# A change to a kernel

A Trainium2 kernel in Tile for eight cores. Each change is traced through the code before it is run; then its result is given, and at the end why.

## The inputs

From the reference program:

~~~python
kernel_name = 'mk_seq_postln_d1_jaxref_r4_d93ed7'
~~~

The reference program's inputs, by name, type and shape, before any split over the cores:

~~~text
L0_attn_x: bfloat16 [2, 2048, 256]
L0_attn_w_dw: bfloat16 [256, 3]
L0_attn_w_pw: bfloat16 [256, 256]
L0_attn_w_qkv: bfloat16 [768, 256]
L0_attn_w_o: bfloat16 [256, 256]
L0_attn_w_gate: bfloat16 [256, 256]
L0_attn_b_gate: bfloat16 [256]
L0_attn_ln_g: bfloat16 [256]
L0_attn_ln_b: bfloat16 [256]
L0_attn_w_moe_gate: bfloat16 [4, 256]
L0_attn_w1: bfloat16 [4, 1024, 256]
L0_attn_b1: bfloat16 [4, 1024]
L0_attn_w2: bfloat16 [4, 256, 1024]
L0_attn_b2: bfloat16 [4, 256]
L0_ffn_W_router: bfloat16 [256, 8]
L0_ffn_b_router: bfloat16 [8]
L0_ffn_W1: bfloat16 [8, 256, 1024]
L0_ffn_b1: bfloat16 [8, 1024]
L0_ffn_W2: bfloat16 [8, 1024, 256]
L0_ffn_b2: bfloat16 [8, 256]
~~~

## The kernel

This version passes the check below. Parts that the changes do not touch are left out, as marked.

~~~python
import numpy as np
import ml_dtypes
import concourse.bass as bass
from concourse import mybir
from concourse.libnrt import PhysicalAddress, logical_to_physical_core_id
from concourse.kernels.custom_comms.operand import get_peer_info
BF = mybir.dt.bfloat16
F32 = mybir.dt.float32
I32 = mybir.dt.int32
U32 = mybir.dt.uint32
ACT = mybir.ActivationFunctionType
ALU = mybir.AluOpType
AX = mybir.AxisListType
ENGT = mybir.EngineType
NOSYNC = mybir.DependencyInfo(mybir.DependencyClass.NoSync, mybir.DependencyReason.DATA)
ALL8 = [list(range(8))]
NPBF = ml_dtypes.bfloat16
T = 512
NB = 4
D = 256
HB = 2
HT = 256
def input_shard_spec():
    return {
        "L0_attn_w1": (("core_a", "core_b"), "hbm", None),
        "L0_attn_w2": (("core_a", "core_b"), None, "hbm"),
    }
def _tables():
# ... lines 29 to 35 left out
    cs = np.zeros((4, 128, 2, T), np.float32)
# ... lines 37 to 44 left out
    ident = np.eye(128)
# ... lines 46 to 51 left out
    con1 = np.concatenate(
        [np.tile(causal, (1, 4)), np.tile((causal - 1) * 1e30, (1, 4)), bd, bd], axis=1
# ... lines 54 to 65 left out
    even = ((d // 16) % 2 == 0).astype(np.float32)
# ... lines 67 to 76 left out
def _peer(arm, q):
    ph = logical_to_physical_core_id(arm.logical - arm.logical % 8 + q, arm.node_id_4)
    return PhysicalAddress.from_phys(ph, node_id=arm.node_id_4)
def _engines(src, dst):
    return bin(get_peer_info(src, dst).peer_dma_mask).count("1")
def kernel(tc, ins, outs):
    from contextlib import ExitStack
    with ExitStack() as es:
        _body(tc, ins, outs, es)
def _body(tc, ins, outs, es):
    from contextlib import ExitStack
    nc = tc.nc
    V, S, G, PE = nc.vector, nc.scalar, nc.gpsimd, nc.tensor
# ... lines 90 to 99 left out
    def ct(shape, dt, name, tag=None):
        return cp.tile(shape, dt, name=name, tag=tag or name)
    def wt(shape, dt, name, tag=None, bufs=2):
        return wk.tile(shape, dt, name=name, tag=tag or name, bufs=bufs)
    def pmm(shape, dt=F32):
        return ps.tile(shape, dt, name="mm", tag="mm", bufs=3)
    turns = {"tr": 0, "acc": 0}
    def pone(name, i, shape, dt=F32):
        return ps.tile(shape, dt, name=name + str(i), tag=name + str(i), bufs=1)
    def ptr(shape, dt=BF):
        turns["tr"] ^= 1
        return pone("tr", turns["tr"], shape, dt)
    def pacc(shape, dt=F32):
        turns["acc"] ^= 1
        return pone("acc", turns["acc"], shape, dt)
    def pfa(shape, dt=F32):
        return ps.tile(shape, dt, name="fa", tag="fa", bufs=1)
    def behind(m, first):
        tc.add_manual_dep(m.ins, first.ins.name, NOSYNC, reason="first write of the bank")
# ... lines 119 to 122 left out
    x_tok = ct([128, NB, D], BF, "x_tok")
    nc.sync.dma_start(out=x_tok[:], in_=x[bass.ds(pid * T, T), :].rearrange("(b p) d -> p b d", p=128))
    wpn = ct([128, 2, D], BF, "wpn")
    nc.scalar.dma_start(out=wpn[:], in_=ins["L0_attn_w_pw"].rearrange("(b p) d -> p b d", p=128))
    wdw = ct([128, 2, 3], BF, "wdw")
    nc.gpsimd.dma_start(out=wdw[:], in_=ins["L0_attn_w_dw"].rearrange("(k p) j -> p k j", p=128))
    x_h = ct([3, D], BF, "x_h")
    nc.sync.dma_start(out=x_h[:], in_=x[bass.ds((pid * T + 4093) % 4096, 3), :])
    wqn = ct([128, 6, D], BF, "wqn", "wqn")
    nc.scalar.dma_start(out=wqn[:], in_=ins["L0_attn_w_qkv"].rearrange("(b p) d -> p b d", p=128))
    pc = ct([128, 12], F32, "pc")
    nc.sync.dma_start(out=pc[:], in_=pc_d[bass.ds(pid * 128, 128), :])
    w1s = ct([128, 4, D], BF, "w1s")
    nc.sync.dma_start(out=w1s[:], in_=ins["L0_attn_w1"].rearrange("a (b p) d -> p (a b) d", p=128))
    cs = ct([128, 2, T], BF, "cs")
    nc.sync.dma_start(out=cs[:].rearrange("p a t -> p (a t)"), in_=cs_d[bass.ds((pid % 4) * 128, 128), :])
    w2s = ct([128, 2, 512], BF, "w2s")
    nc.sync.dma_start(out=w2s[:], in_=ins["L0_attn_w2"].rearrange("a (k p) f -> p (a k) f", p=128))
    con1 = ct([128, 1296], BF, "con1")
    nc.sync.dma_start(out=con1[:], in_=con1_d[:, :])
    won = ct([128, 2, D], BF, "won")
    nc.sync.dma_start(out=won[:], in_=ins["L0_attn_w_o"].rearrange("(b p) d -> p b d", p=128))
    wgn = ct([128, 2, D], BF, "wgn")
    nc.sync.dma_start(out=wgn[:], in_=ins["L0_attn_w_gate"].rearrange("(b p) d -> p b d", p=128))
    bg = ct([128, D], BF, "bg")
    G.memset(bg[:], 0.0)
    nc.sync.dma_start(out=bg[0:1, :], in_=ins["L0_attn_b_gate"].rearrange("(a d) -> a d", a=1))
    vr = ct([128, 128], BF, "vr")
    G.memset(vr[:], 0.0)
    nc.sync.dma_start(out=vr[112:114, :], in_=ins["L0_attn_ln_g"].rearrange("(f p) -> f p", p=128))
    nc.sync.dma_start(out=vr[114:116, :], in_=ins["L0_attn_ln_b"].rearrange("(f p) -> f p", p=128))
    nc.sync.dma_start(out=vr[0:32, :], in_=ins["L0_attn_b1"].rearrange("e (f p) -> (e f) p", p=128))
    nc.sync.dma_start(out=vr[32:96, :], in_=ins["L0_ffn_b1"].rearrange("e (f p) -> (e f) p", p=128))
    nc.sync.dma_start(out=vr[116:124, :], in_=ins["L0_attn_w_moe_gate"].rearrange("e (f p) -> (e f) p", p=128))
    b2a = ct([128, D], BF, "b2a")
    G.memset(b2a[:], 0.0)
    nc.sync.dma_start(out=b2a[0:4, :], in_=ins["L0_attn_b2"][:, :])
    b2f = ct([128, D], BF, "b2f")
    G.memset(b2f[:], 0.0)
    nc.sync.dma_start(out=b2f[0:8, :], in_=ins["L0_ffn_b2"][:, :])
    con2 = ct([128, 928], BF, "con2")
    nc.sync.dma_start(out=con2[:], in_=con2_d[:, :])
    conf = ct([128, 136], F32, "conf")
    nc.sync.dma_start(out=conf[:], in_=conf_d[:, :])
    wr_b = ct([128, 2, 8], BF, "wr_b")
    nc.sync.dma_start(out=wr_b[:], in_=ins["L0_ffn_W_router"].rearrange("(k p) e -> p k e", p=128))
    br_b = ct([128, 8], BF, "br_b")
    nc.sync.dma_start(out=br_b[:], in_=ins["L0_ffn_b_router"].rearrange("(a d) -> a d", a=1).to_broadcast([128, 8]))
    ident = idt[:, 0:128]
    rot = idt[:, 128:256]
    cmask = con1[:, 0:512]
# ... lines 174 to 183 left out
    hm0, hm1 = pc[:, 0:1], pc[:, 1:2]
    even, odd = pc[:, 2:3], pc[:, 3:4]
    rmask = pc[:, 4:12]
    zbf = ct([128, 512], BF, "zbf")
# ... lines 188 to 194 left out
    wdf = ct([128, 2, 3], F32, "wdf")
    wpd = ct([128, 3, 2, D], BF, "wpd")
    wqT = ct([128, 2, 768], BF, "wqT", "wqT")
    wrT = ct([128, 2, 512], BF, "wrT")
    xT = ct([128, 2, 515], BF, "xT", "xT")
    x1T = ct([128, 2, 513], BF, "x1T")
    wsh = ct([128, 2, 1024], BF, "wsh")
    W8a = ct([128, 8, 1024], BF, "W8a")
    W8b = ct([128, 8, 1024], BF, "W8b")
    qT = ct([128, 2, T], BF, "qT", "qT")
    kT = ct([128, 2, T], BF, "kT")
    kTm = ct([128, 2, 2, T], BF, "kTm", "kTm")
    kt = ct([128, NB, D], BF, "kt", "kt")
    snd = ct([128, 34], F32, "snd")
    rcv = ct([128, 8, 34], F32, "rcv")
    woT = ct([128, 2, D], BF, "woT")
    wgT = ct([128, 2, D], BF, "wgT")
    vc = ct([128, 128], F32, "vc")
    wmg = ct([128, 2, 4], BF, "wmg")
    wr = ct([128, 2, 8], F32, "wr")
    br = ct([128, 8], F32, "br")
    wheel = [0]
    def bank(shape, dt=F32):
        wheel[0] += 1
        return (pmm, pmm, pmm, ptr, ptr, pfa)[wheel[0] % 6](shape, dt)
    def keep(n, w=None):
        w = w or pfa([128, 512])
        for _ in range(n):
            PE.matmul(w[:], zbf[:, 0:128], zbf[:], start=True, stop=True)
    warm = wt([128, 1], F32, "warm")
    S.activation(warm[:], nhalf[:, 0:1], ACT.Exp)
    keep(10)
    V.tensor_copy(wdf[:], wdw[:])
    pw = [ptr([128, 2, 128]) for _ in range(2)]
    for k in range(2):
        for b in range(2):
            PE.transpose(pw[k][:, b, :], wpn[:, b, k * 128 : k * 128 + 128], ident)
    px = [pmm([128, NB, 128], BF) for _ in range(2)]
    for k in range(2):
        for b in range(NB):
            PE.transpose(px[k][:, b, :], x_tok[:, b, k * 128 : k * 128 + 128], ident)
    ph = pmm([128, 2, 4], BF)
    for k in range(2):
        PE.transpose(ph[:, k, 0:3], x_h[0:3, k * 128 : k * 128 + 128], ident[0:3, 0:3])
    for j in range(3):
        V.tensor_scalar(wpd[:, j, 0, :], pw[0][:].rearrange("p b t -> p (b t)"), wdf[:, 0, j : j + 1], None, ALU.mult)
        S.activation(wpd[:, j, 1, :], pw[1][:].rearrange("p b t -> p (b t)"), ACT.Copy, scale=wdf[:, 1, j : j + 1])
    V.tensor_copy(xT[:, 0, 3:515], px[0][:].rearrange("p b t -> p (b t)"))
    S.copy(xT[:, 1, 3:515], px[1][:].rearrange("p b t -> p (b t)"))
    V.tensor_scalar(xT[:, :, 0:3], ph[:, :, 0:3], hm0, None, ALU.mult)
    def qkw(which, mat, tp):
        lo = which * 2
        for k in range(2):
            for b in range(2):
                PE.matmul(tp[:, k, b, :], wqn[:, lo + b, k * 128 : k * 128 + 128], mat, start=True, stop=True)
        return tp
    def qkw_e(which, dst, tp, eng):
        lo = which * 2
        eng(dst[:, :, lo * 128 : lo * 128 + 256], tp[:].rearrange("p k b t -> p k (b t)"))
    def sq(name, i):
        return pone(name, i, [128, 2, 2, 128])
    keep(3)
    k0 = qkw(1, ident, sq("acc", 0))
    k1 = qkw(1, rot, sq("acc", 1))
    qkw_e(1, wqT, k0, V.tensor_copy)
    qkw_e(1, wrT, k1, S.copy)
    v0 = qkw(2, ident, pfa([128, 2, 2, 128]))
    qkw_e(2, wqT, v0, V.tensor_copy)
    def share(i, tp):
        for h in range(2):
            for u in range(4):
                if i == 0:
                    src = w1s[:, u, h * 128 : h * 128 + 128]
                else:
                    fb, k = divmod(h * 4 + u, 2)
                    src = w2s[:, k, fb * 128 : fb * 128 + 128]
                PE.transpose(tp[h][:, u * 128 : u * 128 + 128], src, ident)
    def share_send(i):
        dst = (W8a, W8b)[i]
        with tc.collective(replica_groups=ALL8, shared_outs=[dst[:]], sems=1) as cc:
            inc = cc.remote_dma_broadcast_einops(dst[:], wsh[:, i, :], remote_sem=cc.sems[0], repeat="R p f -> S p R f")
            cc.wait_inc(cc.sems[0], inc, acquire=[dst[:]])
    def conv(c0, n, m):
        p_ = pmm([128, 257])
        for k in range(2):
            for j in range(3):
                PE.matmul(p_[:, 0:n], wpd[:, j, k, m * 128 : m * 128 + 128], xT[:, k, c0 + j : c0 + j + n], start=(k == 0 and j == 0), stop=False)
        PE.matmul(p_[:, 0:n], ident, xT[:, m, c0 + 2 : c0 + 2 + n], start=False, stop=True)
        (S.copy if m == 0 else V.tensor_copy)(x1T[:, m, c0 : c0 + n], p_[:, 0:n])
    conv(0, 257, 0)
    q0 = qkw(0, ident, sq("tr", 0))
    q1 = qkw(0, rot, sq("tr", 1))
    qkw_e(0, wqT, q0, V.tensor_copy)
    qkw_e(0, wrT, q1, S.copy)
    conv(0, 257, 1)
    s0 = [pone("acc", h, [128, 512], BF) for h in range(2)]
    share(0, s0)
    V.tensor_copy(wsh[:, 0, 0:512], s0[0][:])
    S.copy(wsh[:, 0, 512:1024], s0[1][:])
    share_send(0)
    conv(257, 256, 0)
    conv(257, 256, 1)
    def proj(which, c, mat, p_):
        off = which * 256 + c * 128
        for k in range(2):
            PE.matmul(p_[:], mat[:, k, off : off + 128], x1T[:, k, 1:513], start=(k == 0), stop=(k == 1))
        return p_
    def rope_t0(R, c):
        R["t0", c] = wt([128, T], BF, "rp0", None, 4)
        V.tensor_tensor(R["t0", c][:], R["p", c, 0][:], cs[:, 0, :], ALU.mult)
    def rope_p1(R, c):
        R["p1", c] = wt([128, T], BF, "rp1", None, 3)
        S.copy(R["p1", c][:], R["p", c, 1][:])
    def rope_z(R, c):
        t1 = wt([128, T], BF, "rpt")
        V.tensor_tensor(t1[:], R["p1", c][:], cs[:, 1, :], ALU.mult)
        z = wt([128, T], BF, "rpz")
        V.tensor_tensor(z[:], R["t0", c][:], t1[:], ALU.add)
        zm = wt([128, T], BF, "rpm")
        V.tensor_scalar(zm[:], z[:], 0.0, None, ALU.min)
        R["r", c] = wt([128, T], BF, "rpp")
        S.activation(R["r", c][:], z[:], ACT.Relu)
        R["e", c] = wt([128, T], BF, "rpe")
        S.activation(R["e", c][:], zm[:], ACT.Exp)
    def rope_phi(R, c, dst):
        V.tensor_tensor(dst[:, c, :], R["r", c][:], R["e", c][:], ALU.add)
    K_, Q_ = {}, {}
    K_["p", 0, 1] = proj(1, 0, wrT, pmm([128, T]))
    K_["p", 0, 0] = proj(1, 0, wqT, pmm([128, T]))
    K_["p", 1, 1] = proj(1, 1, wrT, pmm([128, T]))
    K_["p", 1, 0] = proj(1, 1, wqT, pone("acc", 1, [128, T]))
    pv = []
    for h in range(2):
        p_ = pone("tr", h, [128, 2, D])
        for i in range(2):
            b = h * 2 + i
            for k in range(2):
                PE.matmul(p_[:, i, :], x1T[:, k, 1 + b * 128 : 129 + b * 128], wqT[:, k, 512:768], start=(k == 0), stop=(k == 1))
        pv.append(p_)
    rope_p1(K_, 0)
    rope_t0(K_, 0)
    rope_p1(K_, 1)
    Q_["p", 0, 1] = proj(0, 0, wrT, pmm([128, T]))
    Q_["p", 0, 0] = proj(0, 0, wqT, pmm([128, T]))
    Q_["p", 1, 1] = proj(0, 1, wrT, pmm([128, T]))
    Q_["p", 1, 0] = proj(0, 1, wqT, pone("acc", 0, [128, T]))
    rope_z(K_, 0)
    rope_t0(K_, 1)
    rope_z(K_, 1)
    rope_phi(K_, 0, kT)
    for c in range(2):
        S.copy(va[:, c * 2 : c * 2 + 2, :, 0:16], pv[c][:].rearrange("p b (h m) -> p b h m", m=16))
    rope_t0(Q_, 0)
    rope_p1(Q_, 0)
    rope_phi(K_, 1, kT)
    s1 = [pfa([128, 512], BF), pone("acc", 1, [128, 512], BF)]
    share(1, s1)
    h1c = wt([128, 2], F32, "h1c")
    V.tensor_scalar(h1c[:], x1T[:, :, 0], hm0, None, ALU.mult)
    V.scalar_tensor_tensor(x1T[:, :, 0], x1T[:, :, 1], hm1, h1c[:], ALU.mult, ALU.add)
    rope_p1(Q_, 1)
    dT = ct([128, 2, T], BF, "dT", "w1s")
    tk = [pone("tr", h, [128, 2, 2, 128], BF) for h in range(2)]
    for h in range(2):
        for i in range(2):
            for c in range(2):
                PE.transpose(tk[h][:, i, c, :], kT[:, c, (h * 2 + i) * 128 : (h * 2 + i) * 128 + 128], ident)
    V.tensor_copy(kt[:, 0:2].rearrange("p b d -> p (b d)"), tk[0][:].rearrange("p b c t -> p (b c t)"))
    S.copy(kt[:, 2:4].rearrange("p b d -> p (b d)"), tk[1][:].rearrange("p b c t -> p (b c t)"))
    for c in range(2):
        G.tensor_scalar(kTm[:, 1, c, :], kT[:, c, :], odd, None, ALU.mult)
    G.tensor_tensor(dT[:], x1T[:, :, 1:513], x1T[:, :, 0:512], ALU.subtract)
    def state(n, p_):
        for c in range(2):
            for b in range(n):
                PE.matmul(p_[:, c, :], kt[:, b, c * 128 : c * 128 + 128], va[:, b, c * 8 : c * 8 + 8, :].rearrange("p h m -> p (h m)"), start=(b == 0), stop=(b == n - 1))
        return p_
    p_ = state(NB, pone("tr", 0, [128, 2, 136]))
    rope_z(Q_, 0)
    stm = wt([128, 272], F32, "stm", bufs=1)
    V.tensor_tensor(stm[:], p_[:].rearrange("p c f -> p (c f)"), bd2, ALU.mult)
    rope_t0(Q_, 1)
    V.tensor_reduce(snd[:].rearrange("p (c m) -> p c m", c=2), stm[:].rearrange("p (c h m) -> p c m h", c=2, m=17), AX.X, ALU.add)
    with tc.collective(replica_groups=ALL8, shared_outs=[rcv[:]], sems=1) as cc:
        inc = cc.remote_dma_broadcast_einops(rcv[:], snd[:], remote_sem=cc.sems[0], repeat="R p f -> S p R f")
        cc.wait_inc(cc.sems[0], inc, acquire=[rcv[:]])
    sl = ct([128, 3, 272], BF, "sl", "wqn")
    def prefix(j, p_):
        state(j + 1, p_)
        V.tensor_tensor(sl[:, j, :], p_[:].rearrange("p c f -> p (c f)"), bd2, ALU.mult)
    rope_z(Q_, 1)
    for c in range(2):
        S.activation(kTm[:, 0, c, :], kT[:, c, :], ACT.Copy, scale=even)
    rope_phi(Q_, 0, qT)
    S.copy(wsh[:, 1, 0:512], s1[0][:])
    S.copy(wsh[:, 1, 512:1024], s1[1][:])
    share_send(1)
    wT = [pone("tr", 1, [128, 2, 2, 128], BF), pone("acc", 1, [128, 2, 2, 128], BF)]
    for src, tp in ((wgn, wT[0]), (won, wT[1])):
        for k in range(2):
            for b in range(2):
                PE.transpose(tp[:, k, b, :], src[:, b, k * 128 : k * 128 + 128], ident)
    rope_phi(Q_, 1, qT)
    prefix(0, pone("tr", 0, [128, 2, 136]))
    for tp, dst, sc in ((wT[0], wgT, 1.0), (wT[1], woT, 0.5)):
        S.activation(dst[:].rearrange("p k e -> p (k e)"), tp[:].rearrange("p k b t -> p (k b t)"), ACT.Copy, scale=sc)
    keep(6)
    gate = ct([128, NB, D], BF, "gate", "w2s")
    def gates_(h):
        p_ = pfa([128, 2, D])
        for i in range(2):
            b = h * 2 + i
            for k in range(2):
                PE.matmul(p_[:, i, :], dT[:, k, b * 128 : b * 128 + 128], wgT[:, k, :], start=(k == 0), stop=False)
            PE.matmul(p_[:, i, :], ones_r0, bg[:], start=False, stop=True)
        S.activation(gate[:, h * 2 : h * 2 + 2, :].rearrange("p b d -> p (b d)"), p_[:].rearrange("p b d -> p (b d)"), ACT.Tanh, scale=0.5)
    x2 = ct([128, NB, D], F32, "x2")
    tp = pone("tr", 1, [128, 128], BF)
    PE.transpose(tp[:], vr[:], ident)
    S.copy(vc[:], tp[:])
    S.copy(wmg[:], tp[:, 116:124].rearrange("p (e k) -> p k e", k=2))
    G.tensor_copy(wr[:], wr_b[:])
    G.tensor_copy(br[:], br_b[:])
    hT = ct([128, 2, T], BF, "hT", "xT")
    gw = ct([128, NB, 4], F32, "gw")
    acc = ct([128, NB, D], F32, "acc")
    gwp = ct([128, NB, 128], BF, "gwp")
    G.memset(gwp[:].rearrange("p b e -> p (b e)"), 0.0)
    def rstd(mv, n):
        rs = wt([128, n], F32, "brs%d" % n)
        V.tensor_scalar(rs[:], mv, 1e-5, None, ALU.add)
        G.tensor_tensor(rs[:], rs[:], nhalf[:, 0:n], ALU.pow)
        return rs
    def stats(mv, src):
        st = wt([128, 6], F32, "bst")
        V.bn_stats(st[:], src)
        V.bn_aggr(mv, st[:])
    A = {}
    def hold(n):
        for _ in range(n):
            yield
    def blk(b):
        return slice(b * 128, b * 128 + 128)
    def scores(b, groups, bank, soft):
        bs = blk(b)
        if ("sT", b) not in A:
            A["sT", b] = wt([128, 4, 512], BF, "sT", "st4", 4)
        sT = A["sT", b]
        P_ = {i: bank([128, 4, 128], F32) for i in groups}
        for i in groups:
            if i in soft:
                PE.matmul(P_[i][:].rearrange("p a t -> p (a t)"), ident, negm, start=True, stop=False, skip_group_check=True)
        for i in groups:
            for c in range(2):
                for j in range(2):
                    PE.matmul(P_[i][:, c * 2 + j, :], kTm[32 * i : 32 * i + 32, j, c, bs], qT[32 * i : 32 * i + 32, c, bs], start=i not in soft, stop=True, skip_group_check=True)
        for i in groups:
            p_ = P_[i][:].rearrange("p a t -> p (a t)")
            if i in soft:
                S.activation(sT[:, i, :], p_, ACT.Relu)
            else:
                V.tensor_tensor(sT[:, i, :], p_, cmask, ALU.mult)
    sp = ct([128, 272], BF, "sp")
    def before():
        rw = wt([128, 8, 34], F32, "stm", bufs=1)
        V.tensor_tensor(rw[:], rcv[:], rmask.unsqueeze(2).to_broadcast([128, 8, 34]), ALU.mult)
        pre = wt([128, 34], F32, "pre")
        V.tensor_reduce(pre[:], rw[:].rearrange("p r m -> p m r"), AX.X, ALU.add)
        for c in range(2):
            V.tensor_tensor(
                sp[:, c * 136 : c * 136 + 136].rearrange("p (h m) -> p h m", m=17),
                bd2[:, 0:136].rearrange("p (h m) -> p h m", m=17),
                pre[:, c * 17 : c * 17 + 17].unsqueeze(1).to_broadcast([128, 8, 17]),
                ALU.mult,
            )
    w1f = ct([128, 16, 1024], BF, "w1f")
    w2f = ct([128, 64, D], BF, "w2f")
    G.tensor_copy(w1f[0:1, :, 0], W8b[0:1, 7, 0:16])
    G.tensor_copy(w2f[0:1, 0:64:8, 0], W8b[0:1, 6, 0:8])
    for e in range(8):
        nc.sync.dma_start(out=w1f[:, e * 2 : e * 2 + 2, :], in_=ins["L0_ffn_W1"][e].rearrange("(k p) f -> p k f", p=128))
        nc.sync.dma_start(out=w2f[:, e * 8 : e * 8 + 8, :], in_=ins["L0_ffn_W2"][e].rearrange("(b p) d -> p b d", p=128))
    def values(b, bank):
        bs = blk(b)
        sT = A["sT", b]
        av = bank([128, 272], F32)
        first = PE.matmul(av[:], ident, zbf[:, 0:272], start=True, stop=False, skip_group_check=True)
        if b > 0:
            for c in range(2):
                PE.matmul(av[:, c * 136 : c * 136 + 136], qT[:, c, bs], sl[:, b - 1, c * 136 : c * 136 + 136], start=False, stop=False, skip_group_check=True)
        for i in range(4):
            for c in range(2):
                for j in range(2):
                    h = c * 8 + i * 2 + j
                    PE.matmul(av[:, h * 17 : h * 17 + 17], sT[:, i, (c * 2 + j) * 128 : (c * 2 + j) * 128 + 128], va[:, b, h, :], start=False, stop=False, skip_group_check=True)
        for c in range(2):
            PE.matmul(av[:, c * 136 : c * 136 + 136], qT[:, c, bs], sp[:, c * 136 : c * 136 + 136], start=False, stop=(c == 1), skip_group_check=True)
        A["av", b] = av
    def divide(b):
        avv = A["av", b][:].rearrange("p (h m) -> p h m", m=17)
        rd = wt([128, 16], F32, "rd")
        V.tensor_scalar(rd[:], avv[:, :, 16], 1e-6, None, ALU.add)
        V.reciprocal(rd[:], rd[:])
        at = wt([128, 16, 16], BF, "at")
        V.tensor_tensor(at[:], avv[:, :, 0:16], rd[:].unsqueeze(2).to_broadcast([128, 16, 16]), ALU.mult)
        A["at", b] = at
    def turn_at(b):
        at = A["at", b]
        tp = ptr([128, 2, 128])
        for k in range(2):
            PE.transpose(tp[:, k, :], at[:].rearrange("p h m -> p (h m)")[:, k * 128 : k * 128 + 128], ident)
        A["ap", b] = tp
    def turned_at(b, copy):
        aT = wt([128, 2, 128], BF, "aT")
        copy(aT[:], A["ap", b][:])
        A["aT", b] = aT
    def project(b, bank):
        aT = A["aT", b]
        po = bank([128, 2, D], F32)
        for k in range(2):
            PE.matmul(po[:, 1, k * 128 : k * 128 + 128], x1T[:, k, 1 + b * 128 : 129 + b * 128], ident, start=True, stop=True, skip_group_check=True)
        for k in range(2):
            PE.matmul(po[:, 0, :], aT[:, k, :], woT[:, k, :], start=(k == 0), stop=(k == 1), skip_group_check=True)
        A["po", b] = po
    def residual(hf, part):
        b0 = hf * HB
        if part == 0:
            A["go"] = [wt([128, D], F32, "go", "rpz") for _ in range(2)]
            A["mv", hf] = wt([128, 2, 2], F32, "bmv")
            A["st"] = [wt([128, 6], F32, "bst") for _ in range(2)]
        for i in range(2):
            b = b0 + i
            po, go, st = A["po", b], A["go"][i], A["st"][i]
            if part == 0:
                V.scalar_tensor_tensor(go[:], gate[:, b, :], 1.0, po[:, 0, :], ALU.add, ALU.mult)
            elif part == 1:
                V.tensor_tensor(x2[:, b, :], go[:], po[:, 1, :], ALU.add)
            elif part == 2:
                V.bn_stats(st[:], x2[:, b, :])
            else:
                V.bn_aggr(A["mv", hf][:, i, :], st[:])
    def scale(hf):
        mv = A["mv", hf]
        rs = rstd(mv[:, :, 1], 2)
        nb = wt([128, 2], F32, "nb")
        V.scalar_tensor_tensor(nb[:], mv[:, :, 0], -1.0, rs[:], ALU.mult, ALU.mult)
        A["rs", hf], A["nb", hf] = rs, nb
    def hidden(b, eng):
        hf, i = divmod(b, 2)
        rs, nb = A["rs", hf], A["nb", hf]
        xh = wt([128, D], BF, "xh")
        if eng is S:
            S.activation(xh[:], x2[:, b, :], ACT.Identity, bias=nb[:, i : i + 1], scale=rs[:, i : i + 1])
        else:
            V.tensor_scalar(xh[:], x2[:, b, :], rs[:, i : i + 1], nb[:, i : i + 1], ALU.mult, ALU.add)
        A["xh", b] = xh
    def hidden_t(b):
        xh = A["xh", b]
        tp = ptr([128, 2, 128])
        for k in range(2):
            PE.transpose(tp[:, k, :], xh[:, k * 128 : k * 128 + 128], ident)
        A["xp", b] = tp
    def hidden_e(b, eng):
        bs, tp = blk(b), A["xp", b]
        for k in range(2):
            if eng is S:
                S.activation(hT[:, k, bs], tp[:, k, :], ACT.Identity, bias=vc[:, 114 + k : 115 + k], scale=vc[:, 112 + k : 113 + k])
            else:
                V.tensor_scalar(hT[:, k, bs], tp[:, k, :], vc[:, 112 + k : 113 + k], vc[:, 114 + k : 115 + k], ALU.mult, ALU.add)
    def gating(hf):
        b0 = hf * HB
        bb = slice(b0, b0 + 2)
        lp = pfa([128, 2, 4], F32)
        for i in range(2):
            for k in range(2):
                PE.matmul(lp[:, i, :], hT[:, k, (b0 + i) * 128 : (b0 + i) * 128 + 128], wmg[:, k, :], start=(k == 0), stop=(k == 1))
        yield
        mx = wt([128, 2], F32, "mx")
        V.tensor_reduce(mx[:], lp[:], AX.X, ALU.max)
        lg = wt([128, 2, 4], F32, "lg")
        V.tensor_tensor(lg[:], lp[:], mx[:].unsqueeze(2).to_broadcast([128, 2, 4]), ALU.subtract)
        yield from hold(3)
        th = wt([128, 2, 4], F32, "th")
        S.activation(th[:], lg[:], ACT.Tanh, scale=0.5)
        yield from hold(2)
        de = wt([128, 2, 4], F32, "de")
        V.tensor_scalar(de[:], th[:], -1.0, 1.0, ALU.mult, ALU.add)
        V.reciprocal(de[:], de[:])
        ex = wt([128, 2, 4], F32, "ex")
        V.scalar_tensor_tensor(ex[:], th[:], 1.0, de[:], ALU.add, ALU.mult)
        yield
        sm = wt([128, 2], F32, "sm")
        V.tensor_reduce(sm[:], ex[:], AX.X, ALU.add)
        V.reciprocal(sm[:], sm[:])
        V.tensor_tensor(gw[:, bb, :], ex[:], sm[:].unsqueeze(2).to_broadcast([128, 2, 4]), ALU.mult)
        V.tensor_copy(gwp[:, bb, 0:4], gw[:, bb, :])
        yield from hold(8)
        tp = pfa([128, 2, 128], BF)
        for i in range(2):
            PE.transpose(tp[:, i, :], gwp[:, b0 + i, :], ident)
        yield
        gT = wt([128, 2, 128], BF, "gT")
        V.tensor_copy(gT[:], tp[:])
        yield from hold(4)
        p_ = pfa([128, 2, D])
        for i in range(2):
            PE.matmul(p_[:, i, :], gT[:, i, :], b2a[:], start=True, stop=False)
            PE.matmul(p_[:, i, :], ident, x_tok[:, b0 + i, :], start=False, stop=True)
        yield
        for i in range(2):
            V.tensor_tensor(acc[:, b0 + i, :], p_[:, i, :], x2[:, b0 + i, :], ALU.add)
            yield
    def tail():
        prefix(2, ptr([128, 2, 136], F32))
        yield
        scores(3, (0, 1), ptr, ())
        yield from hold(7)
        scores(3, (2, 3), ptr, ())
        yield from hold(7)
        values(2, ptr)
        yield
        yield
        divide(2)
        values(3, ptr)
        turn_at(2)
        yield
# ... lines 621 to 626 left out
        yield
        project(2, ptr)
        yield from hold(2)
        project(3, ptr)
        yield
        for part in range(4):
            residual(1, part)
            yield from hold(2)
        scale(1)
        yield from hold(10)
        hidden(2, V)
# ... lines 638 to 647 left out
    H = {}
    def moe_up(m, c):
        hf, e = divmod(m, 4)
        t0 = hf * HT
        if c == 0:
            H[m] = wt([128, 8, HT], BF, "hid", "st4", 4)
        hid = H[m]
        p_ = pmm([128, 2, HT])
        for u in range(2):
            fb = c * 2 + u
            R, fi = 2 * e + fb // 4, fb % 4
            for k in range(2):
                PE.matmul(p_[:, u, :], W8a[:, R, k * 512 + fi * 128 : k * 512 + fi * 128 + 128], hT[:, k, t0 : t0 + HT], start=(k == 0), stop=(k == 1))
        for u in range(2):
            fb = c * 2 + u
            S.activation(hid[:, fb, :], p_[:, u, :], ACT.Silu, bias=vc[:, e * 8 + fb : e * 8 + fb + 1])
    def moe_down(m, c):
        hf, e = divmod(m, 4)
        if c == 0:
            H["y", m] = pacc([128, 2, D])
        hid, y = H[m], H["y", m]
        i = c // 2
        b = hf * HB + i
        for fb in range(c % 2 * 4, c % 2 * 4 + 4):
            R, fi = 2 * e + fb // 4, fb % 4
            PE.matmul(y[:, i, :], hid[:, fb, i * 128 : i * 128 + 128], W8b[:, R, fi * 256 : fi * 256 + 256], start=(fb == 0), stop=(fb == 7))
        if c == 3 and m < 7:
            for i in range(2):
                moe_acc(m, i)
    def moe_acc(m, i):
        hf, e = divmod(m, 4)
        b = hf * HB + i
        V.scalar_tensor_tensor(acc[:, b, :], H["y", m][:, i, :], gw[:, b, e : e + 1], acc[:, b, :], ALU.mult, ALU.add)
    x3 = ct([128, NB, D], F32, "x3", "kTm")
    x3b = ct([128, NB, D], BF, "x3b", "qT")
    wgt = ct([128, NB, 8], F32, "wgt")
    mine = ct([128, NB, D], BF, "mine", "kt")
    ENG = {"P": (PE, ENGT.PE), "A": (S, ENGT.Activation), "V": (V, ENGT.DVE)}
    yTs = ct([128, 3, 2, HT], BF, "yTs", "wqT")
    G.memset(yTs[:].rearrange("p i a b -> p (i a b)"), 0.0)
    TW = ct([128, 2, 2, 8, 2], BF, "TW")
    for hf in range(2):
        G.tensor_copy(TW[:, hf], tokc)
    regs = {}
    for key, (eng, _) in ENG.items():
        one = eng.alloc_register("one" + key)
        eng.reg_mov(one, 1)
        two = eng.alloc_register("two" + key)
        eng.reg_mov(two, 2)
        st = eng.alloc_register("st" + key)
        eng.reg_mov(st, 256 if key == "A" else 128)
        regs[key] = (one, two, st)
    def normed(hf, dst, lag):
        b0 = hf * HB
        mv = wt([128, 2, 2], F32, "bmv2")
        for i in range(2):
            stats(mv[:, i, :], acc[:, b0 + i, :])
            yield
        rs = rstd(mv[:, :, 1], 2)
        yield from hold(3 + 4 * lag)
        for i in range(2):
            V.tensor_scalar(dst[:, b0 + i, :], acc[:, b0 + i, :], mv[:, i, 0:1], rs[:, i : i + 1], ALU.subtract, ALU.mult)
            yield
    def route(hf, q, bank):
# ... lines 712 to 727 left out
        yield from hold(1 + 2 * lag)
        x3Tf = wt([128, 2, 2, 128], F32, "x3Tf", "rpt")
        S.copy(x3Tf[:].rearrange("p a b c -> p (a b c)"), tpf[:].rearrange("p a b c -> p (a b c)"))
        yield from hold(2 + 2 * lag)
        lp = bank([128, 2, 8], F32)
# ... lines 733 to 738 left out
        lo = wt([128, 2, 8], F32, "lo")
        V.tensor_tensor(lo[:], lp[:], br[:].unsqueeze(1).to_broadcast([128, 2, 8]), ALU.add)
        for i in range(2):
            V.max(m8[:, i, :], lo[:, i, :])
# ... lines 743 to 750 left out
        tt = wt([128, 2], F32, "tt")
        S.activation(tt[:], df[:], ACT.Tanh, scale=0.5)
        yield from hold(1 + 2 * lag)
        ww = wt([128, 2, 2], F32, "ww")
        V.tensor_scalar(ww[:, :, 1], tt[:], 0.5, 0.5, ALU.mult, ALU.add)
        V.tensor_scalar(ww[:, :, 0], tt[:], -0.5, 0.5, ALU.mult, ALU.add)
        yield
        wa = wt([128, 2, 2, 8], F32, "wa")
        for j in range(2):
            for i in range(2):
                V.tensor_scalar(wa[:, j, i, :], iota8, i8f[:, i, j : j + 1], ww[:, i, j : j + 1], ALU.is_equal, ALU.mult)
            yield
        V.tensor_tensor(wgt[:, b0 : b0 + 2, :], wa[:, 0], wa[:, 1], ALU.add)
        M = wt([128, 2, 8], BF, "M")
        V.tensor_scalar(M[:], wgt[:, b0 : b0 + 2, :], 0.0, None, ALU.is_gt)
# ... lines 766 to 777 left out
        ov = wt([1, 8], F32, "ov")
        V.tensor_scalar(ov[:], cr[0:1, 2, :], 128.0, 127.0, ALU.is_gt, ALU.mult)
        V.tensor_scalar(cnt[:, 8:16], ov[:], 1.0, None, ALU.add)
        r1 = wt([128, 2, 8], F32, "r1")
        V.scalar_tensor_tensor(r1[:], cr[:, 0:2, :], 1.0, M[:], ALU.add, ALU.mult)
        q["r1"] = r1
        wtp = bank([128, 2, 128], BF)
# ... lines 785 to 803 left out
    def onehot(i, half=None):
        q, e = Q[i // 8], i % 8
        if half != 1:
            q["P", e] = wt([128, 2, HT], BF, "P", "rp0", 4)
        P = q["P", e]
        for tb in (0, 1) if half is None else (half,):
            V.tensor_scalar(P[:, tb, :], iota1, q["r1"][:, tb, e : e + 1], None, ALU.is_equal)
    def gather_x(i):
        q, e = Q[i // 8], i % 8
        n1 = q["sh"]["P"][e][0]
        b0, P = q["hf"] * HB, q["P", e]
        xp = pone("tr", 0, [128, 2, HT])
        for k in range(2):
            for tb in range(2):
                PE.matmul(xp[:, k, :].shape_from_register(n1), x3b[:, b0 + tb, k * 128 : k * 128 + 128], P[:, tb, :].shape_from_register(n1), start=(tb == 0), stop=(tb == 1))
        xe = wt([128, 2, HT], BF, "xe", "rp1", 3)
        n2 = q["sh"]["A"][e][1]
        S.activation(xe[:].shape_from_register(n2), xp[:].shape_from_register(n2), ACT.Copy)
        q["xe", e] = xe
    def gather_t(i):
        q, e = Q[i // 8], i % 8
        P = q["P", e]
        twp = pone("tr" if i == 0 else "acc", 1, [128, 2, 2])
        for sb in range(2):
            for tb in range(2):
                PE.matmul(twp[:, sb, :], P[:, tb, sb * 128 : sb * 128 + 128], TW[:, q["hf"], tb, e, :], start=(tb == 0), stop=(tb == 1))
        q["tw", e] = twp
    def slots(i):
        q, e = Q[i // 8], i % 8
        tw = wt([128, 2, 2], F32, "tw", None, 3)
        S.copy(tw[:], q["tw", e][:])
        q["tw", e] = tw
    def scatter(i):
        q, e = Q[i // 8], i % 8
        tw = q["tw", e]
        PT = wt([128, HT], BF, "PT", None, 4)
        V.tensor_scalar(PT[:], iota1, tw[:, 0, 0:1], tw[:, 0, 1:2], ALU.is_equal, ALU.mult)
        PT2 = wt([128, HT], BF, "PT2", None, 4)
        G.tensor_scalar(PT2[:], iota1, tw[:, 1, 0:1], tw[:, 1, 1:2], ALU.is_equal, ALU.mult)
        q["PT", e] = (PT, PT2)
    def up(i, c):
# ... lines 845 to 853 left out
        for u in range(2):
            fb = c * 2 + u
            for k in range(2):
                PE.matmul(p_[:, u, :].shape_from_register(n1["P"]), w1f[:, e * 2 + k, fb * 128 : fb * 128 + 128], xe[:, k, :].shape_from_register(n1["P"]), start=(k == 0), stop=(k == 1))
        for u in range(2):
            fb = c * 2 + u
# ... lines 860 to 862 left out
            else:
                V.tensor_scalar(hid[:, fb, :].shape_from_register(n1["V"]), p_[:, u, :].shape_from_register(n1["V"]), bias, 0.0, ALU.add, ALU.max)
    def down(i, c):
        q, e = Q[i // 8], i % 8
        sh = q["sh"]
        hid = q["hid", e]
        n1 = {k: sh[k][e][0] for k in sh}
        yT = yTs[:, e % 3]
        if c == 0:
            q["yp", e] = pone("acc", 0, [128, 2, HT])
        yp = q["yp", e]
        k = c // 2
        for fb in range(c % 2 * 4, c % 2 * 4 + 4):
            PE.matmul(yp[:, k, :].shape_from_register(n1["P"]), w2f[:, e * 8 + fb, k * 128 : k * 128 + 128], hid[:, fb, :].shape_from_register(n1["P"]), start=(fb == 0), stop=(fb == 7))
        if c == 3:
            n2 = sh["A"][e][1]
            S.activation(yT.shape_from_register(n2), yp[:].shape_from_register(n2), ACT.Copy)
    def turn(i):
        q, e = Q[i // 8], i % 8
        n2 = q["sh"]["P"][e][1]
        yT = yTs[:, e % 3]
        ys = pone("tr", 1, [128, 2, 2, 128])
        for k in range(2):
            PE.matmul(ys[:, 0, k, :], yT[:, k, 0:128], ident, start=True, stop=True)
        for k in range(2):
            PE.matmul(ys[:, 1].shape_from_register(n2), yT[:, k, 128:256], id0[:, 128 - 128 * k : 384 - 128 * k].rearrange("p (a s) -> p a s", a=2).shape_from_register(n2), start=(k == 0), stop=(k == 1))
        q["ys", e] = ys
    def turned(i):
        q, e = Q[i // 8], i % 8
        n2 = q["sh"]["V"][e][1]
        ys = q["ys", e]
        yb = wt([128, 2, 2, 128], BF, "yb", "rpm", 2)
        S.copy(yb[:, 0], ys[:, 0])
        V.tensor_copy(yb[:, 1].shape_from_register(n2), ys[:, 1].shape_from_register(n2))
        q["yb", e] = yb
    def comb(i):
# ... lines 899 to 902 left out
        if e == 0:
            q["fa"] = pfa([128, 2, D])
            first = PE.matmul(q["fa"][:, 0, :], q["wT"][:, 0, :], b2f[:], start=True, stop=False, skip_group_check=True)
            behind(PE.matmul(q["fa"][:, 1, :], q["wT"][:, 1, :], b2f[:], start=False, stop=False, skip_group_check=True), first)
        fa = q["fa"]
        for tb in range(2):
# ... lines 909 to 912 left out
    def finish(q):
        hf, fa = q["hf"], q["fa"]
        b0 = hf * HB
        for tb in range(2):
            V.tensor_tensor(acc[:, b0 + tb, :], fa[:, tb, :], x3[:, b0 + tb, :], ALU.add)
            yield
        yield from normed(hf, mine, 1)
    def deliver(hf):
# ... lines 921 to 925 left out
                r = arm.logical % 8
                if r != 0:
                    me = get_peer_info(arm.pa, _peer(arm, 0))
                    cc.remote_dma(allo[:, r, bb], mine[:, bb], remote_sem=cc.sems[0], pid=me.peer_pid, routing_id=me.peer_routing_id, dma_engine_mask=me.peer_dma_mask)
                else:
                    cc.wait_entry_barrier(synchronizes=[allo[:, :, bb]])
                    cc.wait_inc(cc.sems[0], sum(_engines(_peer(arm, q_), arm.pa) for q_ in range(1, 8)), acquire=[allo[:, :, bb]])
        for c in range(b0, b0 + 2):
            nc.sync.dma_start(out=orow[:, :, c, :], in_=allo[:, :, c])
    Q = {0: {}, 1: {}}
    side, gates = [], []
    def slot(n=1):
        for _ in range(n):
            for line in (side, gates):
                if line and next(line[0], line) is line:
                    line.pop(0)
    def drain():
        while side or gates:
            slot()
    def at(f, i, *a):
        if 0 <= i < 16:
            f(i, *a)
    scores(0, (0, 1, 2, 3), bank, (1, 2, 3))
    before()
    scores(1, (0, 1, 2, 3), bank, (1, 2, 3))
    values(0, pacc)
    gates_(0)
    divide(0)
    values(1, pacc)
    divide(1)
    turn_at(0)
    turned_at(0, S.copy)
    keep(2)
    turn_at(1)
    turned_at(1, S.copy)
    project(0, pmm)
    project(1, pmm)
    S.activation(warm[:], pc[:, 0:1], ACT.Silu)
    gates_(1)
    for part in range(4):
        residual(0, part)
    scores(2, (0, 1), ptr, (0, 1))
    scale(0)
    hidden(0, V)
    hidden(1, V)
    prefix(1, pacc([128, 2, 136]))
    keep(5)
    hidden_t(0)
    hidden_t(1)
    hidden_e(0, V)
    hidden_e(1, S)
    scores(2, (2, 3), bank, (2, 3))
    turns["acc"] = 1
    gates.append(gating(0))
    side.append(tail())
    for m in range(-1, 8):
        if m == 3:
            while side:
                slot()
            gates.append(gating(1))
        if m == 4:
            side.append(route(0, Q[0], ptr))
        for c in range(4):
            if m + 1 < 8:
                moe_up(m + 1, c)
                slot(2 if m < 2 else 1)
            if m == 6 and c == 3:
                drain()
                onehot(0)
            if m == 7:
                if c == 0:
                    gather_x(0)
                    onehot(1)
                else:
                    up(0, c - 1)
                if c == 2:
                    gather_t(0)
                    gather_x(1)
            if c == 3 and m in (0, 4):
                while gates:
                    slot()
            if m >= 0:
                moe_down(m, c)
                slot(2 if m < 2 or m == 3 else 1)
    up(0, 3)
    slots(0)
    onehot(2)
    side.append(route(1, Q[1], pmm))
    for i in range(0, 18):
        for c in range(4):
# ... lines 1016 to 1042 left out
~~~

## The check

Each version is built for the chip and then run in the instruction-level simulator with its race detector on. The run must end, and the outputs must be finite and agree with the reference within bounds. A version can fail by a data race, a semaphore race, a deadlock, NaN or inf, wrong values, a read of memory that it has not written, or a refusal by the build. The simulator fills memory that was never written with NaN and refuses most reads of bytes that still belong to an earlier tile. Tile gives a tile its slot at its first write; tiles of one tag take their slots in the order in which the code first writes them, while other ready work may be reordered; a deadlock over slots is found when the kernel is built.

## Change 1, to the kernel above

~~~diff
--- before.py
+++ after.py
@@ -216,7 +216,7 @@
     wheel = [0]
     def bank(shape, dt=F32):
         wheel[0] += 1
-        return (pmm, pmm, pmm, ptr, ptr, pfa)[wheel[0] % 6](shape, dt)
+        return (pmm, pmm, pmm, ptr, ptr)[wheel[0] % 5](shape, dt)
     def keep(n, w=None):
         w = w or pfa([128, 512])
         for _ in range(n):
@@ -305,11 +305,14 @@
     def rope_p1(R, c):
         R["p1", c] = wt([128, T], BF, "rp1", None, 3)
         S.copy(R["p1", c][:], R["p", c, 1][:])
+    def rope_t1(R, c):
+        R["t1", c] = wt([128, T], BF, "rpt")
+        V.tensor_tensor(R["t1", c][:], R["p1", c][:], cs[:, 1, :], ALU.mult)
     def rope_z(R, c):
-        t1 = wt([128, T], BF, "rpt")
-        V.tensor_tensor(t1[:], R["p1", c][:], cs[:, 1, :], ALU.mult)
-        z = wt([128, T], BF, "rpz")
-        V.tensor_tensor(z[:], R["t0", c][:], t1[:], ALU.add)
+        R["z", c] = wt([128, T], BF, "rpz")
+        V.tensor_tensor(R["z", c][:], R["t0", c][:], R["t1", c][:], ALU.add)
+    def rope_e(R, c):
+        z = R["z", c]
         zm = wt([128, T], BF, "rpm")
         V.tensor_scalar(zm[:], z[:], 0.0, None, ALU.min)
         R["r", c] = wt([128, T], BF, "rpp")
@@ -338,9 +341,13 @@
     Q_["p", 0, 0] = proj(0, 0, wqT, pmm([128, T]))
     Q_["p", 1, 1] = proj(0, 1, wrT, pmm([128, T]))
     Q_["p", 1, 0] = proj(0, 1, wqT, pone("acc", 0, [128, T]))
+    rope_t1(K_, 0)
+    rope_t0(K_, 1)
     rope_z(K_, 0)
-    rope_t0(K_, 1)
+    rope_t1(K_, 1)
+    rope_e(K_, 0)
     rope_z(K_, 1)
+    rope_e(K_, 1)
     rope_phi(K_, 0, kT)
     for c in range(2):
         S.copy(va[:, c * 2 : c * 2 + 2, :, 0:16], pv[c][:].rearrange("p b (h m) -> p b h m", m=16))
@@ -370,35 +377,37 @@
                 PE.matmul(p_[:, c, :], kt[:, b, c * 128 : c * 128 + 128], va[:, b, c * 8 : c * 8 + 8, :].rearrange("p h m -> p (h m)"), start=(b == 0), stop=(b == n - 1))
         return p_
     p_ = state(NB, pone("tr", 0, [128, 2, 136]))
+    rope_t1(Q_, 0)
     rope_z(Q_, 0)
     stm = wt([128, 272], F32, "stm", bufs=1)
     V.tensor_tensor(stm[:], p_[:].rearrange("p c f -> p (c f)"), bd2, ALU.mult)
-    rope_t0(Q_, 1)
+    rope_e(Q_, 0)
     V.tensor_reduce(snd[:].rearrange("p (c m) -> p c m", c=2), stm[:].rearrange("p (c h m) -> p c m h", c=2, m=17), AX.X, ALU.add)
     with tc.collective(replica_groups=ALL8, shared_outs=[rcv[:]], sems=1) as cc:
         inc = cc.remote_dma_broadcast_einops(rcv[:], snd[:], remote_sem=cc.sems[0], repeat="R p f -> S p R f")
         cc.wait_inc(cc.sems[0], inc, acquire=[rcv[:]])
+    for c in range(2):
+        S.activation(kTm[:, 0, c, :], kT[:, c, :], ACT.Copy, scale=even)
     sl = ct([128, 3, 272], BF, "sl", "wqn")
     def prefix(j, p_):
         state(j + 1, p_)
         V.tensor_tensor(sl[:, j, :], p_[:].rearrange("p c f -> p (c f)"), bd2, ALU.mult)
+    keep(4, pone("tr", 0, [128, 512]))
+    wT = pone("tr", 1, [128, 2, 2, 2, 128], BF)
+    for i, src in enumerate((wgn, won)):
+        for k in range(2):
+            for b in range(2):
+                PE.transpose(wT[:, i, k, b, :], src[:, b, k * 128 : k * 128 + 128], ident)
+    rope_t0(Q_, 1)
+    rope_t1(Q_, 1)
     rope_z(Q_, 1)
-    for c in range(2):
-        S.activation(kTm[:, 0, c, :], kT[:, c, :], ACT.Copy, scale=even)
     rope_phi(Q_, 0, qT)
-    S.copy(wsh[:, 1, 0:512], s1[0][:])
-    S.copy(wsh[:, 1, 512:1024], s1[1][:])
-    share_send(1)
-    wT = [pone("tr", 1, [128, 2, 2, 128], BF), pone("acc", 1, [128, 2, 2, 128], BF)]
-    for src, tp in ((wgn, wT[0]), (won, wT[1])):
-        for k in range(2):
-            for b in range(2):
-                PE.transpose(tp[:, k, b, :], src[:, b, k * 128 : k * 128 + 128], ident)
+    rope_e(Q_, 1)
+    for i, (dst, sc) in enumerate(((wgT, 1.0), (woT, 0.5))):
+        S.activation(dst[:].rearrange("p k e -> p (k e)"), wT[:, i].rearrange("p k b t -> p (k b t)"), ACT.Copy, scale=sc)
+    prefix(0, pone("tr", 0, [128, 2, 136]))
     rope_phi(Q_, 1, qT)
-    prefix(0, pone("tr", 0, [128, 2, 136]))
-    for tp, dst, sc in ((wT[0], wgT, 1.0), (wT[1], woT, 0.5)):
-        S.activation(dst[:].rearrange("p k e -> p (k e)"), tp[:].rearrange("p k b t -> p (k b t)"), ACT.Copy, scale=sc)
-    keep(6)
+    keep(4, pone("tr", 0, [128, 512]))
     gate = ct([128, NB, D], BF, "gate", "w2s")
     def gates_(h):
         p_ = pfa([128, 2, D])
@@ -684,7 +693,6 @@
     mine = ct([128, NB, D], BF, "mine", "kt")
     ENG = {"P": (PE, ENGT.PE), "A": (S, ENGT.Activation), "V": (V, ENGT.DVE)}
     yTs = ct([128, 3, 2, HT], BF, "yTs", "wqT")
-    G.memset(yTs[:].rearrange("p i a b -> p (i a b)"), 0.0)
     TW = ct([128, 2, 2, 8, 2], BF, "TW")
     for hf in range(2):
         G.tensor_copy(TW[:, hf], tokc)
@@ -947,6 +955,9 @@
             f(i, *a)
     scores(0, (0, 1, 2, 3), bank, (1, 2, 3))
     before()
+    S.copy(wsh[:, 1, 0:512], s1[0][:])
+    S.copy(wsh[:, 1, 512:1024], s1[1][:])
+    share_send(1)
     scores(1, (0, 1, 2, 3), bank, (1, 2, 3))
     values(0, pacc)
     gates_(0)
@@ -982,6 +993,7 @@
         if m == 3:
             while side:
                 slot()
+            V.memset(yTs[:].rearrange("p i a b -> p (i a b)"), 0.0)
             gates.append(gating(1))
         if m == 4:
             side.append(route(0, Q[0], ptr))
~~~

### Trace

1. The diff in order.
   - `bank` loses `pfa`; the wheel is now modulo 5 (PSUM tags mm, tr0, tr1).
   - `rope_z` is split into `rope_t1` (tag rpt), `rope_z` (rpz) and `rope_e` (rpm, rpp, rpe).
   - The K calls are reordered over those tags.
   - The Q calls are reordered: `rope_t0(Q_, 1)` comes later (reads acc0), and the even `kTm` products come earlier. `keep(4, pone("tr", 0, ...))` appears twice. `wT` becomes one tile on tr1. The two `wsh[:, 1]` copies and `share_send(1)` leave this place.
   - The `G.memset` of `yTs` (tag wqT) is removed.
   - The two `wsh[:, 1]` copies and `share_send(1)` reappear after `before()`; they read `s1` (fa, acc1) and fill `W8b`.
   - `V.memset(yTs)` is added in the loop at m == 3.

2. Do the new bank turns collide? Counting `wheel` from 1:
   - `scores(0)` takes indices 1, 2, 3, 4: mm, mm, tr, tr.
   - `scores(1)` takes 0, 1, 2, 3: mm, mm, mm, tr.
   - `scores(2, (2, 3))` takes 4, 0: tr, mm.

   `ptr` turns: the two `pw` calls leave the turn at 0, so `scores(0)` uses tr1, tr0 and `scores(1)` uses tr1. `turn_at` then uses tr0, tr1, the first half of `scores(2)` tr0, tr1, `hidden_t` tr0, tr1, and group 2 of `scores(2)` tr0. The turn ends at 0, where it ended before the change (two fewer and two more calls cancel). At each reuse the earlier tile's readers are written first, for example `hidden_e(0, V)` before group 2 takes tr0. At most three mm tiles are open in `scores(1)`, against `bufs=3`. No cycle over slots is visible.

3. Can the split rope tags starve? Tag rpt has two slots: t1 of K0, then K1, and `rope_z(K_, 0)` reads K0 before either Q tile is written. Tag rpz: K0, K1, Q0, Q1; `rope_e(K_, 0)` is the last reader of K0's z and precedes `rope_z(Q_, 0)`. `rope_e(K_, 1)` precedes `rope_z(Q_, 1)`. Tags rpp and rpe: `rope_phi(K_, 0, kT)` and `rope_phi(K_, 1, kT)` precede `rope_e(Q_, 0)` and `rope_e(Q_, 1)`. Tag rp1 has three slots; its fourth tile, Q1, needs K0's p1 free, and `rope_t1(K_, 0)` reads it earlier. Each new dictionary key ("t1", "z") is set before it is read, for all four (R, c) pairs.

4. Does the late `rope_t0(Q_, 1)` still find its bank? `Q_["p", 1, 0]` is in acc0. The next acc0 tile is the second `pacc`, in `values(1, pacc)`, much later. The first `pacc`, in `values(0, pacc)`, goes to acc1. This one is safe.

5. Does tr0 and tr1 use hold? On tr0 the writes run: `state(NB, ...)`, `keep`, `prefix(0)`, `keep`. The `stm` product reads the first, and the `sl[:, 0, :]` product reads the third, each written before the next tile. A `[128, 512]` F32 tile is 2048 bytes, one bank. On tr1 the new `wT` is 2·2·2·128 bf16 elements = 2048 bytes, also one bank. Its eight transposes accumulate nothing; the Trainium skill's PSUM page says a narrow transpose overwrites and lands each element properly at unit step with even, word-aligned runs, which 128-element runs are. Both `S.activation` reads of `wT` precede the `tp` transpose of `vr` on tr1. The operand `wT[:, i]` flattens to 512 elements against 512 in `wgT` or `woT`.

6. Do the moved `wsh[:, 1]` copies keep `s1` alive? `s1[0]` holds the single fa bank and `s1[1]` holds acc1 from `share(1, s1)` on. Between that and the copies, fa would be taken by `keep` without a bank; that is gone from this stretch, the old `keep(6)` included, and `bank` no longer takes fa. `gates_(0)` takes fa and `values(0, pacc)` takes acc1, both after the copies. The slots close.

7. Who reads `W8b` relative to `share_send(1)`? The only printed writer is the broadcast: `dst = (W8a, W8b)[i]`, then `remote_dma_broadcast_einops(dst[:], wsh[:, i, :], ...)` with `cc.wait_inc(..., acquire=[dst[:]])`. For i = 1 that call is now traced after `scores(0, ...)` and `before()`.

   Reads of `W8b`: `moe_down` uses `W8b[:, R, ...]`, traced in the m loop, after the send. The other two stand at body level, right after `w1f` and `w2f` are made:
   - `G.tensor_copy(w1f[0:1, :, 0], W8b[0:1, 7, 0:16])`
   - `G.tensor_copy(w2f[0:1, 0:64:8, 0], W8b[0:1, 6, 0:8])`

   They are not inside `before()`: its body ends with the `sp` products, and `w1f = ct(...)` is back at the indentation of `_body`. They are therefore traced when `_body` reaches them, ahead of the line `scores(0, (0, 1, 2, 3), bank, (1, 2, 3))` near the end.

8. Is there an earlier write under that name? `W8b = ct([128, 8, 1024], BF, "W8b")` only names the tile, with its own tag. `share_send(0)` writes `W8a`. The printed code between the declaration and the two copies has no other `W8b` access. In the version before the change, `share_send(1)` stood before `wT`, so the two reads followed the acquire. That made them hold back the expert-weight DMAs until `W8b` had landed.

   After the change the reads come first in trace order. Dependencies follow trace order, so the copies cannot depend on a later write; the later collective is ordered after them instead. The tile has had no first write, so it has not even been given a slot when it is read. On every core partition 0 of `W8b` rows 7 and 6 is read with nothing stored there.

9. Does the overwrite of `w1f` and `w2f` excuse it? The DMAs `nc.sync.dma_start(out=w1f[:, e * 2 : e * 2 + 2, :], ...)` and the matching `w2f` ones do replace the copied elements. The outputs need not carry the bad values. The read itself remains, and it is of bytes no one wrote.

10. Is the moved `yTs` memset sound? Tag wqT: `proj` and the `pv` matmuls are the last readers of `wqT`, long before m == 3. Readers of `yTs` are in `turn`, called after the MoE loop as far as printed (the final loop is left out). VectorE may write bf16 to SBUF. It closes.

11. Do the earlier even `kTm` products read finished data? Both halves of `kT` are written by `rope_phi(K_, 0, kT)` and `rope_phi(K_, 1, kT)` above, and `scores` reads `kTm` later. The later tile on that tag, `x3`, is untouched. The left-out parts (among them `_tables`, `comb`, `deliver`, `residual`, `route`, `tail`) do not decide any of this.

12. Weighing: PSUM turns, tags and the memset all close. The one fault is the pair of `G.tensor_copy` reads of `W8b`, left behind when its writer moved below them. It is met on every schedule, since no write of `W8b` precedes them. The forecast is a read of never-written memory. A NaN report on the way or a builder refusal of an unallocated tile is a less exact description of the same fault.

Verdict before the run: it reads memory that it has not written, or goes out of bounds (chance of passing: 4 in 100).

### Result

The version read memory that it had not written, or went out of bounds.

~~~text
concourse.bass_interp.WorkerFailure: Worker process crashed during simulation: 1 (exit code 1), 2 (exit code 1), 3 (exit code 1), 5 (exit code 1), 7 (exit code 1), 8 (exit code 1)
Worker 1 raised RuntimeError: Attempt to read data for sbuf tensor W8b_171 (id: 38) accessed memory that's uninitialized
(The other workers' errors are in this exception's `raised`, and on stderr.)
~~~

## Trying a fix

Step 8 found this fault: worker 1's uninitialized sbuf tensor `W8b_171` (id: 38) is the `W8b` read by the two `G.tensor_copy` lines. Copies and dependent weight DMAs must follow the moved `share_send(1)`, keeping the hold until `W8b` lands; the other workers' messages are cut.

~~~diff
--- before.py
+++ after.py
@@ -479,9 +479,4 @@
     w1f = ct([128, 16, 1024], BF, "w1f")
     w2f = ct([128, 64, D], BF, "w2f")
-    G.tensor_copy(w1f[0:1, :, 0], W8b[0:1, 7, 0:16])
-    G.tensor_copy(w2f[0:1, 0:64:8, 0], W8b[0:1, 6, 0:8])
-    for e in range(8):
-        nc.sync.dma_start(out=w1f[:, e * 2 : e * 2 + 2, :], in_=ins["L0_ffn_W1"][e].rearrange("(k p) f -> p k f", p=128))
-        nc.sync.dma_start(out=w2f[:, e * 8 : e * 8 + 8, :], in_=ins["L0_ffn_W2"][e].rearrange("(b p) d -> p b d", p=128))
     def values(b, bank):
         bs = blk(b)
@@ -959,4 +954,9 @@
     S.copy(wsh[:, 1, 512:1024], s1[1][:])
     share_send(1)
+    G.tensor_copy(w1f[0:1, :, 0], W8b[0:1, 7, 0:16])
+    G.tensor_copy(w2f[0:1, 0:64:8, 0], W8b[0:1, 6, 0:8])
+    for e in range(8):
+        nc.sync.dma_start(out=w1f[:, e * 2 : e * 2 + 2, :], in_=ins["L0_ffn_W1"][e].rearrange("(k p) f -> p k f", p=128))
+        nc.sync.dma_start(out=w2f[:, e * 8 : e * 8 + 8, :], in_=ins["L0_ffn_W2"][e].rearrange("(b p) d -> p b d", p=128))
     scores(1, (0, 1, 2, 3), bank, (1, 2, 3))
     values(0, pacc)
~~~

Both copies now come after the collective that acquires `W8b`, so they wait for its count. The 16 DMAs still follow the copies and overwrite their elements, before `up` and `down` read the weights. No tile or byte of space is added. The Pool copies wait on sends whose inputs, `s1` and `wsh`, need nothing from them, so no cycle is seen. A second fault hidden behind the early crash is the main remaining risk. Chance of passing: 87 in 100.

The patched version passed the check.

The run confirms that the patched version passes as a whole, though it was not run on a chip. The patch cures the fault and keeps the late `share_send(1)`. It gives up the early start that the failing version's code allowed the 16 weight DMAs: they are held again until `W8b` has landed. No run tested the hold itself, nor the other hunks of the change one by one. The printed code shows no other read of `W8b` above its send.

## Why change 1 failed

`cc.wait_inc` declares a count, and this core's reads and writes of the buffers in `acquire=` that come later in the code wait for it; an earlier read does not wait for that count. The printed code and the two runs agree with this. Before the change `share_send(1)` stood above both copies, so the acquire protected them.

On a chip the copied elements are overwritten by the `w1f` and `w2f` DMAs before use, so by the code only the checker objects to the values; the intended delay of the loads would be lost. Not run on a chip.

The trace in hindsight. Steps 7 and 8 decided it: the indentation puts the copies outside `before()`, hence above the moved send.

Step 2 is false in "two fewer and two more calls cancel": `scores(1)` makes one `ptr` call where it made none, and `scores(2, (2, 3))` makes one where it made two, so one more and one fewer cancel; the ten calls after the two `pw` calls, in both versions, still end the turn at 0.

Step 8 says the tile "has not even been given a slot when it is read"; the error arose in a running simulation and names a placed sbuf tensor, so the build did give it an address; the message does not show whether the later first write brought it. That also settles the doubt in step 12 about a builder refusal or NaN.

Step 11 is false in listing `residual` among the left-out parts: it is printed whole, and it does not touch `W8b`.

To carry over. When a collective is moved down, find every read or write of its `acquire` buffer that must wait for the count, including token copies that exist only to delay DMAs, and check that each still stands after the `cc.wait_inc` in the code.
